# Language-biased top-two mixture-of-LoRA linear layer with a residual

A Trainium2 kernel in raw Bass, and a series of changes to it. Each change is traced through the code, then its result is given.

The kernel handles 2048 tokens as 16 tiles of 128, with three slots of `x_hi`, `x_lo`, `base_ps` and `heads_ps` used in rotation. The scalar and vector engines round fp32 operands to FP32R parts, and the vector engine subtracts to get the remainders (GPSIMD does the subtraction for x), and the tensor engine sums three products per chunk over four chunks of the contraction. One group of columns holds half of W, the LoRA heads and the router logits; the other holds the rest of W. The vector engine picks the top two experts, gates the heads and, once they have been transposed and multiplied by B into the same banks, adds x and hands the tile to the store. Every order between engines and DMA loads comes from explicit semaphore counts, most of them one increment per tile.

## The reference

~~~python
import numpy as np
import jax
import jax.numpy as jnp
def _softmax(x, axis=-1):
    return jax.nn.softmax(x, axis=axis)
def _gelu(x):
    return jax.nn.gelu(x, approximate=True)
def _silu(x):
    return jax.nn.silu(x)
def _sigmoid(x):
    return jax.nn.sigmoid(x)
def _layernorm(x, axis=-1, eps=1e-05):
    m = jnp.mean(x, axis=axis, keepdims=True)
    v = jnp.var(x, axis=axis, keepdims=True)
    return (x - m) / jnp.sqrt(v + eps)
def _scatter_add(tgt, idx, src, axis=0):
    return tgt.at[idx].add(src)
def _segment_sum(src, seg, n):
    return jax.ops.segment_sum(src, seg, n)
kernel_name = 'mk_cond_resid_d1_seqx_r8_9592f3'
def setup_inputs(seed: int=0):
    np.random.seed(seed)
    _w = jnp.asarray
    def _rec_inputs():
        import jax
        import jax.numpy as jnp
        _rk = jax.random.key(seed)
        x = -0.000125 + 0.9999 * jax.random.normal(jax.random.fold_in(_rk, 1), (64, 32, 512), jnp.float32)
        _lenS = 32 - jax.random.randint(jax.random.fold_in(_rk, 7), (64,), 0, max(1, 32 // 4) + 1, jnp.int32)
        _lenS2 = 32 - jax.random.randint(jax.random.fold_in(_rk, 8), (64,), 0, max(1, 32 // 4) + 1, jnp.int32)
        itok_B_0_7 = jax.random.randint(jax.random.fold_in(_rk, 11), (64,), 0, 8, jnp.int32)
        return (x, itok_B_0_7)
    x, itok_B_0_7 = _rec_inputs()
    def _L0_cond_setup():
        import jax, jax.numpy as jnp
        import numpy as np
        TOP_K = 2
        LANG_BIAS = 5.0
        SCALING = 32.0 / 16.0
        LANGUAGE_PAD_ID = -1
        key = jax.random.key(seed)
        ks = jax.random.split(key, 6)
        B, T, D, O, E, R = (4, 256, 512, 512, 8, 16)
        x = jax.random.normal(ks[0], (B, T, D), dtype=jnp.float32)
        language_ids = jax.random.randint(ks[1], (B,), 0, E).astype(jnp.int64)
        W = jax.random.normal(ks[2], (O, D), dtype=jnp.float32) * (1.0 / np.sqrt(D))
        Wr = jax.random.normal(ks[3], (E, D), dtype=jnp.float32) * (1.0 / np.sqrt(D))
        A = jax.random.normal(ks[4], (E, R, D), dtype=jnp.float32) * (1.0 / np.sqrt(D))
        Bm = jax.random.normal(ks[5], (O, R), dtype=jnp.float32) * 0.0
        Bm = jnp.broadcast_to(Bm, (E, O, R)) + jax.random.normal(ks[5], (E, O, R), dtype=jnp.float32) * 0.02
        return {'x': x, 'language_ids': language_ids, 'W': W, 'Wr': Wr, 'A': A, 'B': Bm}
    _L0_cond_all = _L0_cond_setup()
    _L0_cond_in = {k: v for k, v in _L0_cond_all.items() if k in ('W', 'Wr', 'A', 'B')}
    del _L0_cond_all
    return {'x': x, 'itok_B_0_7': itok_B_0_7, 'L0_cond_W': _L0_cond_in['W'], 'L0_cond_Wr': _L0_cond_in['Wr'], 'L0_cond_A': _L0_cond_in['A'], 'L0_cond_B': _L0_cond_in['B']}
def reference(x, itok_B_0_7, L0_cond_W, L0_cond_Wr, L0_cond_A, L0_cond_B):
    import jax
    import jax.numpy as jnp
    def _L0_cond_ref(x, language_ids, W, Wr, A, B):
        import jax, jax.numpy as jnp
        import numpy as np
        TOP_K = 2
        LANG_BIAS = 5.0
        SCALING = 32.0 / 16.0
        LANGUAGE_PAD_ID = -1
        base = jnp.einsum('btd,od->bto', x, W)
        E = Wr.shape[0]
        logits = jnp.einsum('btd,ed->bte', x.astype(jnp.float32), Wr.astype(jnp.float32))
        expert_targets = language_ids
        valid = expert_targets >= 0
        tgt = jnp.where(valid, expert_targets, 0)
        bias = jax.nn.one_hot(tgt, E, dtype=logits.dtype) * LANG_BIAS
        bias = jnp.where(valid[:, None], bias, 0.0)
        logits = logits + bias[:, None, :]
        topw, topi = jax.lax.top_k(logits, TOP_K)
        weights = jax.nn.softmax(topw, axis=-1)
        gates = jnp.sum(jax.nn.one_hot(topi, E, dtype=weights.dtype) * weights[..., None], axis=-2)
        gates = gates.astype(x.dtype)
        h = jnp.einsum('btd,erd->bter', x, A)
        lora_out = jnp.einsum('bter,bte,eor->bto', h, gates, B)
        return base + SCALING * lora_out
    x = x + _L0_cond_ref(x, itok_B_0_7, L0_cond_W, L0_cond_Wr, L0_cond_A, L0_cond_B)
    return x
_drawn_inputs = setup_inputs
def setup_inputs(seed=0):
    import zlib
    import numpy as np
    out = dict(_drawn_inputs(seed))
    spreads = {}
    factors = {'L0_cond_Wr': 5.002}
    for name, (base, spread) in spreads.items():
        noise = np.random.default_rng([zlib.crc32(name.encode()), seed]).standard_normal(out[name].shape)
        drawn = base * np.exp(spread * noise) if base else spread * noise
        out[name] = jnp.asarray(drawn.astype(out[name].dtype))
    for name, factor in factors.items():
        out[name] = (out[name] * factor).astype(out[name].dtype)
    return out
~~~

## The kernel

This version passes the check below.

~~~python
import concourse.bass as bass
from concourse import mybir
from contextlib import ExitStack
FP32 = mybir.dt.float32
FP32R = mybir.dt.float32r
BF16 = mybir.dt.bfloat16
I32 = mybir.dt.int32
U32 = mybir.dt.uint32
ALU = mybir.AluOpType
ACT = mybir.ActivationFunctionType
P = 128
SEQS, SEQ_LEN, D = 64, 32, 512
O = 512
E, R = 8, 16
TOKENS = SEQS * SEQ_LEN
TILES = TOKENS // P
KC = D // P
BANK = 512
ER = E * R
BASE = O // 2
REST = O - BASE
HEADS = REST + ER + E
SLOTS = 3
LANG_BIAS = 5.0
SCALING = 2.0
WARM_UP = 9
WIDTH = HEADS + BASE
FIRST = (0, 1)
FIRST_X = len(FIRST) * P
IDS = 4
GROUPS = 4
GROUPED = GROUPS * SLOTS
def cond_resid_program(nc: bass.Bass, first: bass.AP, xT: bass.AP, x: bass.AP,
                       b: bass.AP, out: bass.AP):
    ctx = ExitStack()
    with ctx:
        def sb(name, shape, dt=FP32):
            return ctx.enter_context(nc.sbuf_tensor(name, shape, dt))
        def ps(name):
            return ctx.enter_context(nc.psum_tensor(name, [P, BANK], FP32))
        def sem(name):
            return ctx.enter_context(nc.semaphore(name))
        first_sb = sb("first_sb", [P, KC, FIRST_X + IDS + WIDTH])
        xT_sb = sb("xT_sb", [P, TILES - len(FIRST), KC * P])
        x_sb = sb("x_sb", [P, TILES, D])
        out_sb = sb("out_sb", [P, TILES, O])
        w_hi = sb("w_hi", [P, KC, WIDTH], FP32R)
        w_lo = sb("w_lo", [P, KC, WIDTH], FP32R)
        b_sb = sb("b_sb", [ER, O])
        b_hi = sb("b_hi", [ER, O], FP32R)
        b_lo = sb("b_lo", [ER, O], FP32R)
        expert = sb("expert", [P, E], I32)
        bias = sb("bias", [P, E])
        ident = sb("ident", [P, P])
        x_hi = sb("x_hi", [P, SLOTS, KC * P], FP32R)
        x_lo = sb("x_lo", [P, SLOTS, KC * P], FP32R)
        gh = [sb(f"gh{s}", [P, ER]) for s in range(SLOTS)]
        ghT_hi = [sb(f"ghT_hi{s}", [ER, P], FP32R) for s in range(SLOTS)]
        ghT_lo = [sb(f"ghT_lo{s}", [ER, P], FP32R) for s in range(SLOTS)]
        logits = sb("logits", [P, E])
        top = sb("top", [P, E])
        top_at = sb("top_at", [P, E], U32)
        top_atf = sb("top_atf", [P, 2])
        e2 = sb("e2", [P, 1])
        den = sb("den", [P, 1])
        rden = sb("rden", [P, 1])
        second = sb("second", [P, E])
        gate = sb("gate", [P, E])
        base_ps = [ps(f"base_ps{s}") for s in range(SLOTS)]
        heads_ps = [ps(f"heads_ps{s}") for s in range(SLOTS)]
        ghT_ps = ps("ghT_ps")
        warm_ps = ps("warm_ps")
        x_landed = sem("x_landed")
        xT_third = sem("xT_third")
        xT_group = sem("xT_group")
        x_group = sem("x_group")
        xT_last = sem("xT_last")
        x_last = sem("x_last")
        wh_landed = sem("wh_landed")
        wb_landed = sem("wb_landed")
        chunk_landed = [sem(f"chunk_landed{k}") for k in range(1, KC)]
        b_landed = sem("b_landed")
        out_stored = sem("out_stored")
        ident_zeroed = sem("ident_zeroed")
        ident_made = sem("ident_made")
        expert_made = sem("expert_made")
        bias_made = sem("bias_made")
        wh_hi_made = sem("wh_hi_made")
        w_hi_made = sem("w_hi_made")
        w_lo_made = sem("w_lo_made")
        b_hi_made = sem("b_hi_made")
        b_lo_made = sem("b_lo_made")
        chunk_hi_made = sem("chunk_hi_made")
        chunk_lo_made = sem("chunk_lo_made")
        x_hi_made = sem("x_hi_made")
        x_lo_made = sem("x_lo_made")
        heads_done = sem("heads_done")
        base_done = sem("base_done")
        logits_made = sem("logits_made")
        top_made = sem("top_made")
        top_at_made = sem("top_at_made")
        top_atf_made = sem("top_atf_made")
        e2_made = sem("e2_made")
        den_made = sem("den_made")
        rden_made = sem("rden_made")
        second_made = sem("second_made")
        gate_made = sem("gate_made")
        gh_made = sem("gh_made")
        transposed = sem("transposed")
        ghT_hi_made = sem("ghT_hi_made")
        ghT_lo_made = sem("ghT_lo_made")
        lora_heads_done = sem("lora_heads_done")
        lora_base_done = sem("lora_base_done")
        heads_read = sem("heads_read")
        out_made = sem("out_made")
        heads_cols, base_cols, all_cols = slice(0, HEADS), slice(HEADS, WIDTH), slice(0, WIDTH)
        chunks = [slice(k * P, (k + 1) * P) for k in range(KC)]
        first_x = [first_sb[:, k, 0:FIRST_X].rearrange("p (t c) -> p t c", c=P) for k in range(KC)]
        ids_at = FIRST_X
        ids_sb = first_sb[:, 0, ids_at:ids_at + 1].bitcast(I32)
        w_sb = first_sb[:, :, FIRST_X + IDS:]
        w = first[:, :, FIRST_X + IDS:]
        block = ctx.enter_context(nc.Block())
        @block.sync
        def _(sp):
            def load(dst, src, t, n, landed):
                sp.dma_start(dst[:, bass.ds(t, n), :], src[:, bass.ds(t, n), :]).then_inc(landed, 16)
            def store(t, n):
                sp.dma_start(out[:, bass.ds(t, n), :], out_sb[:, bass.ds(t, n), :]).then_inc(out_stored, 16)
            def load_xT(t, n, landed):
                load(xT_sb, xT, t - len(FIRST), n, landed)
            sp.dma_start(first_sb[:, 0, 0:FIRST_X + IDS], first[:, 0, 0:FIRST_X + IDS]).then_inc(x_landed, 16)
            sp.dma_start(w_sb[:, 0, base_cols], w[:, 0, base_cols]).then_inc(wb_landed, 16)
            for k in range(2, KC):
                sp.dma_start(first_sb[:, k, :], first[:, k, :]).then_inc(chunk_landed[k - 1], 16)
            load_xT(2, 1, xT_third)
            sp.dma_start(b_sb[:, :], b).then_inc(b_landed, 16)
            load_xT(3, SLOTS, xT_group)
            load(x_sb, x, 0, SLOTS, x_group)
            with sp.Fori(0, GROUPS - 2) as g:
                sp.wait_ge(xT_group, 16 * g + 16)
                sp.wait_ge(x_group, 16 * g + 16)
                load_xT(SLOTS * g + 3 + SLOTS, SLOTS, xT_group)
                load(x_sb, x, SLOTS * g + SLOTS, SLOTS, x_group)
            sp.wait_ge(x_group, 16 * (GROUPS - 1))
            load(x_sb, x, GROUPED - SLOTS, SLOTS, x_group)
            load_xT(GROUPED, TILES - GROUPED, xT_last)
            load(x_sb, x, GROUPED, TILES - GROUPED, x_last)
            with sp.Fori(0, GROUPS) as g:
                sp.wait_ge(out_made, SLOTS * g + SLOTS)
                store(SLOTS * g, SLOTS)
            for t in range(GROUPED, TILES - 2):
                sp.wait_ge(out_made, t + 1)
                store(t, 1)
            for t in range(TILES - 2, TILES):
                sp.wait_ge(heads_read, t + 1)
                sp.dma_start(out[:, t, BASE:O], out_sb[:, t, BASE:O]).then_inc(out_stored, 16)
                sp.wait_ge(out_made, t + 1)
                sp.dma_start(out[:, t, 0:BASE], out_sb[:, t, 0:BASE]).then_inc(out_stored, 16)
            sp.wait_ge(out_stored, 16 * (GROUPS + TILES - 2 - GROUPED + 4))
        @block.gpsimd
        def _(pool):
            nc.gpsimd.memset(ident[:, :], 0.0).then_inc(ident_zeroed, 1)
            nc.gpsimd.iota(expert[:, :], pattern=[[1, E]], base=0, channel_multiplier=0).then_inc(expert_made, 1)
            pool.wait_ge(ident_zeroed, 1)
            nc.gpsimd.affine_select(out=ident[:, :], in_=ident[:, :], compare_op=ALU.not_equal, fill=1.0, base=0,
                                    pattern=[[-1, P]], channel_multiplier=1).then_inc(ident_made, 1)
            def x_lower(t, s):
                pool.wait_ge(x_hi_made, t - 1)
                nc.gpsimd.tensor_tensor(x_lo[:, s, :], xT_sb[:, t - len(FIRST), :], x_hi[:, s, :].bitcast(FP32),
                                        ALU.subtract).then_inc(x_lo_made, 1)
            def chunk_lower(k, tiles):
                nc.gpsimd.tensor_tensor(x_lo[:, tiles, chunks[k]], first_x[k][:, tiles, :],
                                        x_hi[:, tiles, chunks[k]].bitcast(FP32), ALU.subtract).then_inc(chunk_lo_made, 1)
            for k in range(KC):
                pool.wait_ge(chunk_hi_made, k + 1)
                if k == 1:
                    chunk_lower(k, slice(0, 1))
                    chunk_lower(k, slice(1, 2))
                else:
                    chunk_lower(k, slice(0, 2))
            pool.wait_ge(b_lo_made, 1)
            x_lower(2, 2)
            with pool.Fori(0, GROUPS) as g:
                for j in range(3, 3 + SLOTS):
                    x_lower(SLOTS * g + j, j % SLOTS)
            for t in range(3 + GROUPED, TILES):
                x_lower(t, t % SLOTS)
        @block.scalar
        def _(act):
            def chunk_upper(k):
                nc.scalar.activation(x_hi[:, 0:2, chunks[k]], first_x[k], ACT.Copy).then_inc(chunk_hi_made, 1)
            def w_upper(k, cols):
                nc.scalar.activation(w_hi[:, k, cols], w_sb[:, k, cols], ACT.Copy).then_inc(w_hi_made, 1)
            def x_upper(t, s, landed, count):
                act.wait_ge(landed, count)
                if not (isinstance(t, int) and t < SLOTS):
                    act.wait_ge(base_done, t - SLOTS + 1)
                nc.scalar.activation(x_hi[:, s, :], xT_sb[:, t - len(FIRST), :], ACT.Copy).then_inc(x_hi_made, 1)
            def ghT_upper(t, s, src=ghT_ps):
                act.wait_ge(transposed, t + 1)
                nc.scalar.activation(ghT_hi[s][:, :], src[:, 0:P], ACT.Copy).then_inc(ghT_hi_made, 1)
            def exponential(t):
                act.wait_ge(top_made, t + 1)
                nc.scalar.activation(e2[:, :], top[:, 0:1], ACT.Exp, scale=-1.0,
                                     bias=top[:, 1:2]).then_inc(e2_made, 1)
            act.dma_start(w_sb[:, 0, heads_cols], w[:, 0, heads_cols]).then_inc(wh_landed, 16)
            act.dma_start(first_sb[:, 1, :], first[:, 1, :]).then_inc(chunk_landed[0], 16)
            act.wait_ge(x_landed, 16)
            chunk_upper(0)
            act.wait_ge(wb_landed, 16)
            w_upper(0, base_cols)
            for k in range(1, KC):
                act.wait_ge(chunk_landed[k - 1], 16)
                chunk_upper(k)
                w_upper(k, base_cols if k == 1 else all_cols)
            x_upper(2, 2, xT_third, 16)
            act.wait_ge(b_landed, 16)
            nc.scalar.activation(b_hi[:, :], b_sb[:, :], ACT.Copy).then_inc(b_hi_made, 1)
            exponential(0)
            def step(t, j, landed, count):
                x_upper(t + 1, (j + 1) % SLOTS, landed, count)
                ghT_upper(t - 1, (j - 1) % SLOTS)
                exponential(t)
            exponential(1)
            ghT_upper(0, 0)
            with act.Fori(0, GROUPS - 1) as g:
                for j in range(2, 2 + SLOTS):
                    step(SLOTS * g + j, j, xT_group, 16 * g + 16)
            for t in range(GROUPED - 1, TILES - 1):
                step(t, t, xT_last, 16)
            exponential(TILES - 1)
            ghT_upper(TILES - 2, (TILES - 2) % SLOTS)
            ghT_upper(TILES - 1, (TILES - 1) % SLOTS, warm_ps)
        @block.vector
        def _(dve):
            def ghT_lower(t, s, src=ghT_ps):
                dve.wait_ge(ghT_hi_made, t + 1)
                nc.vector.tensor_tensor(ghT_lo[s][:, :], src[:, 0:P], ghT_hi[s][:, :].bitcast(FP32),
                                        ALU.subtract).then_inc(ghT_lo_made, 1)
            def best_two(t, s):
                dve.wait_ge(heads_done, t + 1)
                nc.vector.tensor_tensor(logits[:, :], heads_ps[s][:, HEADS - E:HEADS], bias[:, :],
                                        ALU.add).then_inc(logits_made, 1)
                dve.wait_ge(bias_made, 1)
                dve.wait_ge(logits_made, t + 1)
                nc.vector.max(top[:, :], logits[:, :]).then_inc(top_made, 1)
                dve.wait_ge(bias_made, 1)
                dve.wait_ge(top_made, t + 1)
                nc.vector.max_index(top_at[:, :], top[:, :], logits[:, :]).then_inc(top_at_made, 1)
                dve.wait_ge(top_at_made, t + 1)
                nc.vector.tensor_copy(top_atf[:, :], top_at[:, 0:2]).then_inc(top_atf_made, 1)
                dve.wait_ge(e2_made, t + 1)
                nc.vector.tensor_scalar(den[:, :], e2[:, :], 1.0, 1.0 / SCALING, ALU.add, ALU.mult).then_inc(den_made, 1)
            def gates(t):
                dve.wait_ge(top_atf_made, t + 1)
                nc.vector.tensor_scalar(second[:, :], expert[:, :], top_atf[:, 1:2], e2[:, :],
                                        ALU.is_equal, ALU.mult).then_inc(second_made, 1)
                dve.wait_ge(den_made, t + 1)
                nc.vector.reciprocal(rden[:, :], den[:, :]).then_inc(rden_made, 1)
                dve.wait_ge(second_made, t + 1)
                nc.vector.scalar_tensor_tensor(gate[:, :], expert[:, :], top_atf[:, 0:1], second[:, :],
                                               ALU.is_equal, ALU.add).then_inc(gate_made, 1)
            def gated(t, s):
                dve.wait_ge(rden_made, t + 1)
                dve.wait_ge(gate_made, t + 1)
                nc.vector.scalar_tensor_tensor(
                    gh[s][:, :].rearrange("p (e r) -> p e r", r=R),
                    heads_ps[s][:, REST:REST + ER].rearrange("p (e r) -> p e r", r=R), rden[:, :],
                    gate[:, :].rearrange("p (e a) -> p e a", a=1).to_broadcast([P, E, R]),
                    ALU.mult, ALU.mult).then_inc(gh_made, 1)
            def out_rest(t, s, landed, count):
                dve.wait_ge(lora_heads_done, t + 1)
                dve.wait_ge(landed, count)
                nc.vector.tensor_tensor(out_sb[:, t, BASE:O], heads_ps[s][:, 0:REST], x_sb[:, t, BASE:O],
                                        ALU.add).then_inc(heads_read, 1)
            def out_base(t, s):
                dve.wait_ge(lora_base_done, t + 1)
                nc.vector.tensor_tensor(out_sb[:, t, 0:BASE], base_ps[s][:, 0:BASE], x_sb[:, t, 0:BASE],
                                        ALU.add).then_inc(out_made, 1)
            def step(t, j, landed, count):
                s, before = j % SLOTS, (j - 1) % SLOTS
                ghT_lower(t - 1, before)
                best_two(t, s)
                gates(t)
                gated(t, s)
                out_rest(t - 1, before, landed, count)
                out_base(t - 1, before)
            def w_lower(k, cols):
                nc.vector.tensor_tensor(w_lo[:, k, cols], w_sb[:, k, cols], w_hi[:, k, cols].bitcast(FP32),
                                        ALU.subtract).then_inc(w_lo_made, 1)
            def heads_upper(k):
                nc.vector.tensor_copy(w_hi[:, k, heads_cols], w_sb[:, k, heads_cols]).then_inc(wh_hi_made, 1)
            dve.wait_ge(wh_landed, 16)
            heads_upper(0)
            dve.wait_ge(wh_hi_made, 1)
            w_lower(0, heads_cols)
            dve.wait_ge(w_hi_made, 1)
            w_lower(0, base_cols)
            dve.wait_ge(expert_made, 1)
            dve.wait_ge(x_landed, 16)
            nc.vector.tensor_scalar(bias[:, :], expert[:, :], ids_sb, LANG_BIAS, ALU.is_equal,
                                    ALU.mult).then_inc(bias_made, 1)
            dve.wait_ge(chunk_landed[0], 16)
            heads_upper(1)
            dve.wait_ge(wh_hi_made, 2)
            w_lower(1, heads_cols)
            dve.wait_ge(w_hi_made, 2)
            w_lower(1, base_cols)
            for k in range(2, KC):
                dve.wait_ge(w_hi_made, k + 1)
                w_lower(k, heads_cols)
                w_lower(k, base_cols)
            dve.wait_ge(b_hi_made, 1)
            nc.vector.tensor_tensor(b_lo[:, :], b_sb[:, :], b_hi[:, :].bitcast(FP32),
                                    ALU.subtract).then_inc(b_lo_made, 1)
            best_two(0, 0)
            gates(0)
            gated(0, 0)
            best_two(1, 1)
            ghT_lower(0, 0)
            gates(1)
            gated(1, 1)
            out_rest(0, 0, x_group, 16)
            out_base(0, 0)
            step(2, 2, x_group, 16)
            step(3, 3, x_group, 16)
            with dve.Fori(1, GROUPS) as g:
                for j in range(1, 1 + SLOTS):
                    step(SLOTS * g + j, j, x_group, 16 * g + 16)
            for t in range(GROUPED + 1, TILES - 2):
                step(t, t, x_last, 16)
            t0, t1, t2 = range(TILES - 3, TILES)
            s0, s1, s2 = t0 % SLOTS, t1 % SLOTS, t2 % SLOTS
            ghT_lower(t0, s0)
            best_two(t1, s1)
            gates(t1)
            gated(t1, s1)
            out_rest(t0, s0, x_last, 16)
            out_base(t0, s0)
            best_two(t2, s2)
            ghT_lower(t1, s1)
            gates(t2)
            gated(t2, s2)
            out_rest(t1, s1, x_last, 16)
            out_base(t1, s1)
            ghT_lower(t2, s2, warm_ps)
            out_rest(t2, s2, x_last, 16)
            out_base(t2, s2)
        @block.tensor
        def _(pe):
            def product(dst, s, cols, k, n, last_n=2):
                xs = x_lo if n == 2 else x_hi
                ws = w_lo if n == 1 else w_hi
                return nc.tensor.matmul(dst, xs[:, s, chunks[k]], ws[:, k, cols],
                                        start=(k == 0 and n == 0), stop=(k == KC - 1 and n == last_n))
            def heads_product(s, k, n, last_n=2):
                return product(heads_ps[s][:, 0:HEADS], s, heads_cols, k, n, last_n)
            def base_product(s, k, n):
                return product(base_ps[s][:, 0:BASE], s, base_cols, k, n)
            def heads(s, ks):
                for k in ks:
                    for n in range(3):
                        last = heads_product(s, k, n)
                return last
            def base(s, ks):
                for k in ks:
                    for n in range(3):
                        last = base_product(s, k, n)
                return last
            def transpose(t, s, dst=ghT_ps):
                pe.wait_ge(gh_made, t + 1)
                nc.tensor.transpose(dst[:, 0:P], gh[s][:, :], ident[:, :]).then_inc(transposed, 1)
            def lora(t, s, heads_done_only=False):
                halves = ((heads_ps[s][:, 0:REST], slice(BASE, O), lora_heads_done),
                          (base_ps[s][:, 0:BASE], slice(0, BASE), lora_base_done))
                pe.wait_ge(ghT_hi_made, t + 1)
                for bs in (b_hi, b_lo):
                    for dst, cols, _ in halves:
                        nc.tensor.matmul(dst, ghT_hi[s][:, :], bs[:, cols], start=False, stop=False,
                                         skip_group_check=True)
                pe.wait_ge(ghT_lo_made, t + 1)
                for dst, cols, done in halves:
                    last = nc.tensor.matmul(dst, ghT_lo[s][:, :], b_hi[:, cols], start=False, stop=True,
                                            skip_group_check=True)
                    if done is lora_heads_done or not heads_done_only:
                        last.then_inc(done, 1)
            def tile_ready(t):
                pe.wait_ge(x_hi_made, t - 1)
                pe.wait_ge(x_lo_made, t - 1)
                if not (isinstance(t, int) and t < SLOTS):
                    pe.wait_ge(out_made, t - SLOTS + 1)
            def step(t, j):
                s, before = j % SLOTS, (j - 1) % SLOTS
                tile_ready(t)
                heads(s, (0, 1, 2))
                transpose(t - 1, before)
                heads(s, (3,)).then_inc(heads_done, 1)
                base(s, (0, 1, 2))
                lora(t - 1, before)
                base(s, (3,)).then_inc(base_done, 1)
            ones = nc.const_aps.tensor(1.0, [P, P], BF16)
            ones_moving = nc.const_aps.tensor(1.0, [P, BANK], BF16)
            def warm(times):
                for _ in range(times):
                    nc.tensor.matmul(warm_ps[:, :], ones, ones_moving, start=True, stop=True)
            warm(WARM_UP)
            pe.wait_ge(chunk_hi_made, 1)
            pe.wait_ge(wh_hi_made, 1)
            for t in FIRST:
                heads_product(t, 0, 0)
            pe.wait_ge(w_hi_made, 1)
            for t in FIRST:
                base_product(t, 0, 0)
            pe.wait_ge(chunk_lo_made, 1)
            for t in FIRST:
                heads_product(t, 0, 2)
                base_product(t, 0, 2)
            pe.wait_ge(w_lo_made, 1)
            for t in FIRST:
                heads_product(t, 0, 1)
            pe.wait_ge(w_lo_made, 2)
            for t in FIRST:
                base_product(t, 0, 1)
            for k in range(1, KC):
                pe.wait_ge(chunk_hi_made, k + 1)
                if k == 1:
                    pe.wait_ge(wh_hi_made, 2)
                else:
                    pe.wait_ge(w_hi_made, k + 1)
                for t in FIRST:
                    heads_product(t, k, 0)
                if k == 1:
                    pe.wait_ge(w_hi_made, 2)
                for t in FIRST:
                    base_product(t, k, 0)
                if k == 1:
                    for t in FIRST:
                        pe.wait_ge(chunk_lo_made, t + 2)
                        heads_product(t, 1, 2)
                        base_product(t, 1, 2)
                else:
                    pe.wait_ge(chunk_lo_made, k + 2)
                    for t in FIRST:
                        heads_product(t, k, 2, last_n=1)
                    if k < KC - 1:
                        for t in FIRST:
                            base_product(t, k, 2)
                pe.wait_ge(w_lo_made, 2 * k + 1)
                for t in FIRST:
                    last = heads_product(t, k, 1, last_n=1)
                    if k == KC - 1:
                        last.then_inc(heads_done, 1)
                pe.wait_ge(w_lo_made, 2 * k + 2)
                for t in FIRST:
                    base_product(t, k, 1)
                    if k == KC - 1:
                        base_product(t, k, 2).then_inc(base_done, 1)
            pe.wait_ge(x_hi_made, 1)
            for k in range(KC):
                for n in range(2):
                    heads_product(2, k, n)
            pe.wait_ge(x_lo_made, 1)
            heads_product(2, 0, 2)
            pe.wait_ge(ident_made, 1)
            transpose(0, 0)
            for k in range(1, KC):
                last = heads_product(2, k, 2)
            last.then_inc(heads_done, 1)
            base(2, (0, 1))
            pe.wait_ge(b_lo_made, 1)
            lora(0, 0)
            transpose(1, 1)
            base(2, (2, 3)).then_inc(base_done, 1)
            lora(1, 1)
            step(3, 3)
            with pe.Fori(0, GROUPS - 1) as g:
                for j in range(4, 4 + SLOTS):
                    step(SLOTS * g + j, j)
            for t in range(GROUPED + 1, TILES - 2):
                step(t, t)
            t0, t1, t2 = range(TILES - 3, TILES)
            s0, s1, s2 = t0 % SLOTS, t1 % SLOTS, t2 % SLOTS
            tile_ready(t1)
            heads(s1, (0, 1, 2))
            transpose(t0, s0)
            heads(s1, (3,)).then_inc(heads_done, 1)
            tile_ready(t2)
            heads(s2, (0, 1))
            lora(t0, s0)
            heads(s2, (2, 3)).then_inc(heads_done, 1)
            transpose(t1, s1)
            base(s1, range(KC)).then_inc(base_done, 1)
            base(s2, (0,))
            lora(t1, s1)
            transpose(t2, s2, warm_ps)
            base(s2, (1, 2))
            lora(t2, s2, heads_done_only=True)
            base(s2, (3,)).then_inc(lora_base_done, 1)
def kernel(x, itok_B_0_7, L0_cond_W, L0_cond_Wr, L0_cond_A, L0_cond_B):
    import numpy as np
    import concourse.bacc as bacc
    from concourse.bass_utils import run_bass_kernel_spmd
    x, W, Wr, A, B = (np.asarray(a) for a in (x, L0_cond_W, L0_cond_Wr, L0_cond_A, L0_cond_B))
    tokens = x.reshape(P, TILES, KC, P)
    weights = np.concatenate([W[BASE:], A.reshape(ER, D), Wr, W[:BASE]]).reshape(WIDTH, KC, P).transpose(2, 1, 0)
    xT = tokens.transpose(3, 1, 2, 0)
    ahead = len(FIRST)
    first_x = xT[:, :ahead].transpose(0, 2, 1, 3).reshape(P, KC, FIRST_X)
    ids = np.asarray(itok_B_0_7).astype(np.int32).reshape(SEQS).repeat(P // SEQS).view(np.float32)
    ids = np.broadcast_to(ids.reshape(P, 1, 1), (P, KC, IDS))
    arrays = {
        "in_first": np.concatenate([first_x, ids, weights], axis=2),
        "in_xT": np.ascontiguousarray(xT[:, ahead:]).reshape(P, TILES - ahead, KC * P),
        "in_x": np.ascontiguousarray(tokens).reshape(P, TILES, D),
        "in_b": np.ascontiguousarray(B.transpose(0, 2, 1)).reshape(ER, O),
    }
    nc = bacc.Bacc("TRN2", target_bir_lowering=False, num_devices=1)
    args = [nc.dram_tensor(name, a.shape, mybir.dt.from_np(a.dtype), kind="ExternalInput").ap()
            for name, a in arrays.items()]
    args.append(nc.dram_tensor("out", (P, TILES, O), FP32, kind="ExternalOutput").ap())
    cond_resid_program(nc, *args)
    r = run_bass_kernel_spmd(nc, [arrays], core_ids=[0])
    return r.results[0]["out"].reshape(SEQS, SEQ_LEN, O)
~~~

## The check

Each version is built for the chip and then run in the instruction-level simulator with its race detector on. The run must end, and the outputs must be finite and agree with the reference within bounds. A version can fail by a data race (a PSUM bank conflict among them), a semaphore race, a deadlock, NaN or inf, wrong values, a read of memory that it has not written, or a refusal by the build. The simulator fills memory that was never written with NaN and refuses most reads of bytes that still belong to an earlier tile.

## Change 1, to the kernel above

~~~diff
--- before.py
+++ after.py
@@ -346,7 +346,8 @@
             out_base(t1, s1)
             ghT_lower(t2, s2, warm_ps)
             out_rest(t2, s2, x_last, 16)
-            out_base(t2, s2)
+            dve.wait_ge(lora_base_done, t2 + 1)
+            nc.vector.tensor_copy(out_sb[:, t2, 0:BASE], base_ps[s2][:, 0:BASE]).then_inc(out_made, 1)
         @block.tensor
         def _(pe):
             def product(dst, s, cols, k, n, last_n=2):
~~~

The last tile's `out_base` is replaced by a wait on `lora_base_done` and a `tensor_copy` of `base_ps[s2]` into `out_sb`. Two things are to be checked: whether `base_ps[s2]` already holds the tile's share of `x_sb` when it is copied, and whether `lora_base_done` reaches `t2 + 1` only after every matmul into `base_ps[s2]` has finished.

`t2` is 15 and `s2` is 0. For tile 15 the tensor engine writes into `base_ps[0]` the twelve products of `base(s2, (0,))`, `base(s2, (1, 2))` and `base(s2, (3,))`, the first with `start=True`, and the three matmuls of `lora(t2, s2, heads_done_only=True)`. The host packs `W[:BASE]` with no identity added. `x_sb` is read only by `out_rest`, for columns `BASE:O`, and by `out_base`, which tile 15 no longer calls. The residual for columns 0 to 255 is never added.

`lora` raises `lora_base_done` once for each of tiles 0 to 14. For tile 15 `heads_done_only=True` withholds it, and the last matmul of `base(s2, (3,))` makes it 16, which is `t2 + 1`. Matmuls complete in program order, so all fifteen are finished by then.

The copy is well ordered, but it stores W·x plus the LoRA term where the reference has x added to that. In 128 tokens, 256 columns are short by x itself, whose spread is near 1, so these values disagree.

Verdict: it gives wrong values.

Result: the version gave wrong values.

~~~text
output 0 (64, 32, 512): relative error 1.243e-01 (under 2e-2 is asked for); farthest at (43, 15, 79): -1.0295196771621704 for -5.189621925354004
~~~

## Change 2, to the kernel above

~~~diff
--- before.py
+++ after.py
@@ -113,6 +113,8 @@
         lora_base_done = sem("lora_base_done")
         heads_read = sem("heads_read")
         out_made = sem("out_made")
+        last_x_placed = sem("last_x_placed")
+        last_right_made = sem("last_right_made")
         heads_cols, base_cols, all_cols = slice(0, HEADS), slice(HEADS, WIDTH), slice(0, WIDTH)
         chunks = [slice(k * P, (k + 1) * P) for k in range(KC)]
         first_x = [first_sb[:, k, 0:FIRST_X].rearrange("p (t c) -> p t c", c=P) for k in range(KC)]
@@ -156,6 +158,8 @@
                 sp.wait_ge(heads_read, t + 1)
                 sp.dma_start(out[:, t, BASE:O], out_sb[:, t, BASE:O]).then_inc(out_stored, 16)
                 sp.wait_ge(out_made, t + 1)
+                if t == TILES - 1:
+                    sp.wait_ge(last_right_made, 1)
                 sp.dma_start(out[:, t, 0:BASE], out_sb[:, t, 0:BASE]).then_inc(out_stored, 16)
             sp.wait_ge(out_stored, 16 * (GROUPS + TILES - 2 - GROUPED + 4))
         @block.gpsimd
@@ -229,9 +233,17 @@
                     step(SLOTS * g + j, j, xT_group, 16 * g + 16)
             for t in range(GROUPED - 1, TILES - 1):
                 step(t, t, xT_last, 16)
-            exponential(TILES - 1)
-            ghT_upper(TILES - 2, (TILES - 2) % SLOTS)
-            ghT_upper(TILES - 1, (TILES - 1) % SLOTS, warm_ps)
+            last = TILES - 1
+            act.wait_ge(x_last, 16)
+            act.wait_ge(out_made, last - SLOTS + 1)
+            nc.scalar.activation(base_ps[last % SLOTS][:, 0:BASE], x_sb[:, last, 0:BASE],
+                                 ACT.Copy).then_inc(last_x_placed, 1)
+            exponential(last)
+            ghT_upper(last - 1, (last - 1) % SLOTS)
+            ghT_upper(last, last % SLOTS, warm_ps)
+            act.wait_ge(lora_base_done, last + 1)
+            nc.scalar.activation(out_sb[:, last, BASE // 2:BASE], base_ps[last % SLOTS][:, BASE // 2:BASE],
+                                 ACT.Copy).then_inc(last_right_made, 1)
         @block.vector
         def _(dve):
             def ghT_lower(t, s, src=ghT_ps):
@@ -346,7 +358,8 @@
             out_base(t1, s1)
             ghT_lower(t2, s2, warm_ps)
             out_rest(t2, s2, x_last, 16)
-            out_base(t2, s2)
+            dve.wait_ge(lora_base_done, t2 + 1)
+            nc.vector.tensor_copy(out_sb[:, t2, 0:BASE // 2], base_ps[s2][:, 0:BASE // 2]).then_inc(out_made, 1)
         @block.tensor
         def _(pe):
             def product(dst, s, cols, k, n, last_n=2):
@@ -367,6 +380,13 @@
                 for k in ks:
                     for n in range(3):
                         last = base_product(s, k, n)
+                return last
+            def base_onto_x(s, ks):
+                for k in ks:
+                    for n in range(3):
+                        last = nc.tensor.matmul(base_ps[s][:, 0:BASE], (x_lo if n == 2 else x_hi)[:, s, chunks[k]],
+                                                (w_lo if n == 1 else w_hi)[:, k, base_cols], start=False,
+                                                stop=(k == KC - 1 and n == 2), skip_group_check=True)
                 return last
             def transpose(t, s, dst=ghT_ps):
                 pe.wait_ge(gh_made, t + 1)
@@ -491,12 +511,13 @@
             heads(s2, (2, 3)).then_inc(heads_done, 1)
             transpose(t1, s1)
             base(s1, range(KC)).then_inc(base_done, 1)
-            base(s2, (0,))
+            pe.wait_ge(last_x_placed, 1)
+            base_onto_x(s2, (0,))
             lora(t1, s1)
             transpose(t2, s2, warm_ps)
-            base(s2, (1, 2))
+            base_onto_x(s2, (1, 2))
             lora(t2, s2, heads_done_only=True)
-            base(s2, (3,)).then_inc(lora_base_done, 1)
+            base_onto_x(s2, (3,)).then_inc(lora_base_done, 1)
 def kernel(x, itok_B_0_7, L0_cond_W, L0_cond_Wr, L0_cond_A, L0_cond_B):
     import numpy as np
     import concourse.bacc as bacc
~~~

The last tile's x is copied into `base_ps` before matmuls that accumulate onto it, and the scalar and vector engines each evacuate half the columns. Two things are to be checked: whether the two engines' reads of the one `base_ps` bank are kept apart in time, and whether the written-bits of columns `0:BASE` are set when `base_onto_x` starts with `start=False`.

The vector engine copies `base_ps[s2][:, 0:BASE // 2]` after `dve.wait_ge(lora_base_done, t2 + 1)`. The scalar engine copies columns 128 to 255 after `act.wait_ge(lora_base_done, last + 1)`. Both wait for 16, and both tensors are `base_ps[0]`: 512 FP32 columns, one 2 KiB bank, on all 128 partitions. Neither engine waits for the other's copy; `out_made` at 16 and `last_right_made` are awaited only by the sync engine. The tensor engine's last matmul therefore opens both reads at once. The Trainium skill, "PSUM — Partial Sum Buffer", forbids two engines in one bank and quadrant together, reads included and disjoint columns included.

Tile 12 last used slot 0. Its `base_product` with `k == 0 and n == 0` cleared the bank's written-bits and set those of columns 0 to 255, and no `start=True` matmul reaches that bank afterwards. The scalar engine's write of x leaves bits alone, so `base_onto_x` does accumulate onto x.

The sum is right, but its two unordered readers race on the `base_ps[0]` bank.

Verdict: it fails with a data race.

Result: the version failed with a data race.

~~~text
PsumBankConflict: PSUM bank conflict (core 0): Activation READ(base_ps0) and the earlier DVE READ(base_ps0) both use PSUM bank 0, partitions 0-31, and nothing orders them: the earlier instruction is DVE instruction #204 and engine Activation is only synchronized with DVE instructions through #202. Two engines may not access one 2048-byte PSUM bank within the same 32-partition quadrant at the same time, reads included and whether or not their bytes overlap (here partitions 0-127 on DVE and 0-127 on Activation): the bank is one single-ported RAM per partition and the hardware does not arbitrate. On trn2 the NEFF runs to completion and NRT reports TRAINIUM_NC_ERROR_TYPE_PSUM_COLLISION (NRT_EXEC_COMPLETED_WITH_ERR, code 1004), a colliding read can return corrupted data and a colliding Activation or DVE write is mostly dropped; measured for every pairing of a PE write, an Activation read or write and a DVE read or write in one block, clean across quadrants and across banks. Order the two with a semaphore wait, or put them on different banks. (neuron-cc's scheduler fences such pairs, in a pass concourse does not run; Tile serializes the accesses to each PSUM bank.)
[cut]
~~~

## Change 3, to the kernel above

~~~diff
--- before.py
+++ after.py
@@ -113,6 +113,7 @@
         lora_base_done = sem("lora_base_done")
         heads_read = sem("heads_read")
         out_made = sem("out_made")
+        last_x_placed = sem("last_x_placed")
         heads_cols, base_cols, all_cols = slice(0, HEADS), slice(HEADS, WIDTH), slice(0, WIDTH)
         chunks = [slice(k * P, (k + 1) * P) for k in range(KC)]
         first_x = [first_sb[:, k, 0:FIRST_X].rearrange("p (t c) -> p t c", c=P) for k in range(KC)]
@@ -229,9 +230,14 @@
                     step(SLOTS * g + j, j, xT_group, 16 * g + 16)
             for t in range(GROUPED - 1, TILES - 1):
                 step(t, t, xT_last, 16)
-            exponential(TILES - 1)
-            ghT_upper(TILES - 2, (TILES - 2) % SLOTS)
-            ghT_upper(TILES - 1, (TILES - 1) % SLOTS, warm_ps)
+            last = TILES - 1
+            act.wait_ge(x_last, 16)
+            act.wait_ge(out_made, last - SLOTS + 1)
+            nc.scalar.activation(base_ps[last % SLOTS][:, 0:BASE], x_sb[:, last, 0:BASE],
+                                 ACT.Copy).then_inc(last_x_placed, 1)
+            exponential(last)
+            ghT_upper(last - 1, (last - 1) % SLOTS)
+            ghT_upper(last, last % SLOTS, warm_ps)
         @block.vector
         def _(dve):
             def ghT_lower(t, s, src=ghT_ps):
@@ -346,7 +352,8 @@
             out_base(t1, s1)
             ghT_lower(t2, s2, warm_ps)
             out_rest(t2, s2, x_last, 16)
-            out_base(t2, s2)
+            dve.wait_ge(lora_base_done, t2 + 1)
+            nc.vector.tensor_copy(out_sb[:, t2, 0:BASE], base_ps[s2][:, 0:BASE]).then_inc(out_made, 1)
         @block.tensor
         def _(pe):
             def product(dst, s, cols, k, n, last_n=2):
@@ -367,6 +374,13 @@
                 for k in ks:
                     for n in range(3):
                         last = base_product(s, k, n)
+                return last
+            def base_onto_x(s, ks):
+                for k in ks:
+                    for n in range(3):
+                        last = nc.tensor.matmul(base_ps[s][:, 0:BASE], (x_lo if n == 2 else x_hi)[:, s, chunks[k]],
+                                                (w_lo if n == 1 else w_hi)[:, k, base_cols], start=False,
+                                                stop=(k == KC - 1 and n == 2), skip_group_check=True)
                 return last
             def transpose(t, s, dst=ghT_ps):
                 pe.wait_ge(gh_made, t + 1)
@@ -491,12 +505,13 @@
             heads(s2, (2, 3)).then_inc(heads_done, 1)
             transpose(t1, s1)
             base(s1, range(KC)).then_inc(base_done, 1)
-            base(s2, (0,))
+            pe.wait_ge(last_x_placed, 1)
+            base_onto_x(s2, (0,))
             lora(t1, s1)
             transpose(t2, s2, warm_ps)
-            base(s2, (1, 2))
+            base_onto_x(s2, (1, 2))
             lora(t2, s2, heads_done_only=True)
-            base(s2, (3,)).then_inc(lora_base_done, 1)
+            base_onto_x(s2, (3,)).then_inc(lora_base_done, 1)
 def kernel(x, itok_B_0_7, L0_cond_W, L0_cond_Wr, L0_cond_A, L0_cond_B):
     import numpy as np
     import concourse.bacc as bacc
~~~

The last tile's x is copied into `base_ps` by the scalar engine, `base_onto_x` accumulates there, and a plain copy evacuates the sum. Two things are to be checked: whether the written-bits of columns `0:BASE` are set when the first `start=False` matmul arrives, and whether the waits on `out_made` and `last_x_placed` order the copy after the slot's earlier reader and before that matmul.

The eight PSUM tensors are 2 KiB per partition, one bank each. In `base_ps[0]` the last `start=True` matmul before tile 15 is tile 12's `base_product` at k = 0, n = 0, which sets the written-bits of columns 0 to 255. Tiles 13 and 14 use slots 1 and 2. The Trainium skill, "PSUM — Partial Sum Buffer", says that scalar-engine writes change no bits and that a matmul without the first flag adds where the bit is set. The twelve matmuls of `base_onto_x` and the three of `lora` therefore all add to x.

`act.wait_ge(out_made, last - SLOTS + 1)` waits for 13, which `out_base` of tile 12 reaches, itself after `lora_base_done` 13; `base_ps[0]` then has no earlier reader or writer left. `x_last` covers tiles 12 to 15 of `x_sb`. Reaching 13 needs from the scalar engine nothing later than `ghT_upper(12)` and `exponential(13)`, both issued earlier, so no circle forms. `last_x_placed` holds back the first matmul. The last one raises `lora_base_done` to 16, and the copy then takes x, W·x and LoRA together.

Verdict: it passes the check.

Result: the version passed the check.

## Change 4, on top of change 3

~~~diff
--- before.py
+++ after.py
@@ -78,6 +78,7 @@
         x_last = sem("x_last")
         wh_landed = sem("wh_landed")
         wb_landed = sem("wb_landed")
+        wb1_landed = sem("wb1_landed")
         chunk_landed = [sem(f"chunk_landed{k}") for k in range(1, KC)]
         b_landed = sem("b_landed")
         out_stored = sem("out_stored")
@@ -132,6 +133,7 @@
                 load(xT_sb, xT, t - len(FIRST), n, landed)
             sp.dma_start(first_sb[:, 0, 0:FIRST_X + IDS], first[:, 0, 0:FIRST_X + IDS]).then_inc(x_landed, 16)
             sp.dma_start(w_sb[:, 0, base_cols], w[:, 0, base_cols]).then_inc(wb_landed, 16)
+            sp.dma_start(w_sb[:, 1, base_cols], w[:, 1, base_cols]).then_inc(wb1_landed, 16)
             for k in range(2, KC):
                 sp.dma_start(first_sb[:, k, :], first[:, k, :]).then_inc(chunk_landed[k - 1], 16)
             load_xT(2, 1, xT_third)
@@ -206,7 +208,8 @@
                 nc.scalar.activation(e2[:, :], top[:, 0:1], ACT.Exp, scale=-1.0,
                                      bias=top[:, 1:2]).then_inc(e2_made, 1)
             act.dma_start(w_sb[:, 0, heads_cols], w[:, 0, heads_cols]).then_inc(wh_landed, 16)
-            act.dma_start(first_sb[:, 1, :], first[:, 1, :]).then_inc(chunk_landed[0], 16)
+            act.dma_start(first_sb[:, 1, 0:FIRST_X + IDS + HEADS],
+                          first[:, 1, 0:FIRST_X + IDS + HEADS]).then_inc(chunk_landed[0], 16)
             act.wait_ge(x_landed, 16)
             chunk_upper(0)
             act.wait_ge(wb_landed, 16)
@@ -214,7 +217,11 @@
             for k in range(1, KC):
                 act.wait_ge(chunk_landed[k - 1], 16)
                 chunk_upper(k)
-                w_upper(k, base_cols if k == 1 else all_cols)
+                if k == 1:
+                    act.wait_ge(wb1_landed, 16)
+                    w_upper(k, base_cols)
+                else:
+                    w_upper(k, all_cols)
             x_upper(2, 2, xT_third, 16)
             act.wait_ge(b_landed, 16)
             nc.scalar.activation(b_hi[:, :], b_sb[:, :], ACT.Copy).then_inc(b_hi_made, 1)
@@ -419,20 +426,22 @@
                 for _ in range(times):
                     nc.tensor.matmul(warm_ps[:, :], ones, ones_moving, start=True, stop=True)
             warm(WARM_UP)
+            pe.wait_ge(x_landed, 16)
+            pe.wait_ge(wh_landed, 16)
+            nc.tensor.matmul(heads_ps[0][:, 0:HEADS], first_x[0][:, 0, :], w_sb[:, 0, heads_cols],
+                             start=True, stop=False)
             pe.wait_ge(chunk_hi_made, 1)
             pe.wait_ge(wh_hi_made, 1)
-            for t in FIRST:
-                heads_product(t, 0, 0)
+            heads_product(1, 0, 0)
             pe.wait_ge(w_hi_made, 1)
             for t in FIRST:
                 base_product(t, 0, 0)
             pe.wait_ge(chunk_lo_made, 1)
             for t in FIRST:
-                heads_product(t, 0, 2)
                 base_product(t, 0, 2)
+            heads_product(1, 0, 2)
             pe.wait_ge(w_lo_made, 1)
-            for t in FIRST:
-                heads_product(t, 0, 1)
+            heads_product(1, 0, 1)
             pe.wait_ge(w_lo_made, 2)
             for t in FIRST:
                 base_product(t, 0, 1)
~~~

Chunk 1's base weights get their own load, and tile 0's three chunk-0 heads products become one matmul on the unsplit `first_sb` operands. Two things are to be checked: whether every reader of chunk 1's base columns in `w_sb` is ordered after `wb1_landed`, and whether the single matmul gives `heads_ps[0]` chunk 0's full product with operands landed and the group opened.

The scalar engine's load of chunk 1 now ends at `FIRST_X + IDS + HEADS`, column 652 of `first_sb`, where `w_sb[:, 1, base_cols]` begins; the new sync load brings the remaining 256 columns. Two instructions read them. `w_upper(1, base_cols)` follows `act.wait_ge(wb1_landed, 16)`. `w_lower(1, base_cols)` on the vector engine follows `dve.wait_ge(w_hi_made, 2)`, and the second increment of `w_hi_made` is that same `w_upper`. `chunk_upper(1)` and `heads_upper(1)` read x and heads columns, which `chunk_landed[0]` still covers. Every reader is ordered after its load.

The single matmul takes `first_x[0][:, 0, :]` and `w_sb[:, 0, heads_cols]`, both whole FP32, after `x_landed` and `wh_landed` reach 16. All three of tile 0's `heads_product` calls for k = 0 are gone, so the unsplit product is counted once. It has `start=True`, which opens `heads_ps[0]`; tile 0's later products have k of 1 to 3 and accumulate. Tile 1 keeps its three chunk-0 products, n = 0, 2 and 1, each behind its own wait.

Verdict: it passes the check.

Result: the version passed the check.

## Change 5, on top of change 4

~~~diff
--- before.py
+++ after.py
@@ -23,7 +23,7 @@
 SLOTS = 3
 LANG_BIAS = 5.0
 SCALING = 2.0
-WARM_UP = 9
+WARM_UP = 7
 WIDTH = HEADS + BASE
 FIRST = (0, 1)
 FIRST_X = len(FIRST) * P
@@ -426,13 +426,10 @@
                 for _ in range(times):
                     nc.tensor.matmul(warm_ps[:, :], ones, ones_moving, start=True, stop=True)
             warm(WARM_UP)
-            pe.wait_ge(x_landed, 16)
-            pe.wait_ge(wh_landed, 16)
-            nc.tensor.matmul(heads_ps[0][:, 0:HEADS], first_x[0][:, 0, :], w_sb[:, 0, heads_cols],
-                             start=True, stop=False)
             pe.wait_ge(chunk_hi_made, 1)
             pe.wait_ge(wh_hi_made, 1)
-            heads_product(1, 0, 0)
+            for t in FIRST:
+                heads_product(t, 0, 0)
             pe.wait_ge(w_hi_made, 1)
             for t in FIRST:
                 base_product(t, 0, 0)
~~~

Tile 0's unsplit chunk-0 heads matmul gives way to `heads_product(t, 0, 0)` for both first tiles, and `WARM_UP` drops to 7. Two things are to be checked: whether `heads_ps[0]` receives every chunk-0 product that the output bounds require, and whether the waits on `chunk_hi_made` and `wh_hi_made` cover the operands of both tiles' products.

For chunk 0, tile 0's heads now get `heads_product(0, 0, 0)` alone, since the n = 2 and n = 1 lines, `heads_product(1, 0, 2)` and `heads_product(1, 0, 1)`, name tile 1. x_lo·w_hi and x_hi·w_lo are missing there. Both are rounding residues, small fractions of x_hi·w_hi, in one chunk of four and 128 of 2048 tokens. They shift columns 256 to 511 slightly. In the logits, spread over several units by the factor 5.002, they can change the chosen pair only among experts nearly tied for second place. That swaps LoRA terms of about 0.16 times a gate of at most one half, against outputs near 1.4. The bounds do not need the missing products.

`chunk_upper(0)` writes `x_hi[:, 0:2, chunks[0]]` in one activation, so `chunk_hi_made` at 1 covers both tiles. `heads_upper(0)` raises `wh_hi_made` to 1 with all of `w_hi[:, 0, heads_cols]` written. Each product has `start=True` and opens its own bank. `WARM_UP` changes only matmuls into `warm_ps`, which are read by nobody before the last transpose replaces them.

Verdict: it passes the check.

Result: the version passed the check.

## Change 6, on top of change 4

~~~diff
--- before.py
+++ after.py
@@ -23,7 +23,7 @@
 SLOTS = 3
 LANG_BIAS = 5.0
 SCALING = 2.0
-WARM_UP = 9
+WARM_UP = 7
 WIDTH = HEADS + BASE
 FIRST = (0, 1)
 FIRST_X = len(FIRST) * P
@@ -86,6 +86,8 @@
         ident_made = sem("ident_made")
         expert_made = sem("expert_made")
         bias_made = sem("bias_made")
+        wb0_hi_made = sem("wb0_hi_made")
+        w0_lo_made = sem("w0_lo_made")
         wh_hi_made = sem("wh_hi_made")
         w_hi_made = sem("w_hi_made")
         w_lo_made = sem("w_lo_made")
@@ -212,8 +214,6 @@
                           first[:, 1, 0:FIRST_X + IDS + HEADS]).then_inc(chunk_landed[0], 16)
             act.wait_ge(x_landed, 16)
             chunk_upper(0)
-            act.wait_ge(wb_landed, 16)
-            w_upper(0, base_cols)
             for k in range(1, KC):
                 act.wait_ge(chunk_landed[k - 1], 16)
                 chunk_upper(k)
@@ -304,24 +304,23 @@
                                         ALU.subtract).then_inc(w_lo_made, 1)
             def heads_upper(k):
                 nc.vector.tensor_copy(w_hi[:, k, heads_cols], w_sb[:, k, heads_cols]).then_inc(wh_hi_made, 1)
-            dve.wait_ge(wh_landed, 16)
-            heads_upper(0)
-            dve.wait_ge(wh_hi_made, 1)
-            w_lower(0, heads_cols)
-            dve.wait_ge(w_hi_made, 1)
-            w_lower(0, base_cols)
+            dve.wait_ge(wb_landed, 16)
+            nc.vector.tensor_copy(w_hi[:, 0, base_cols], w_sb[:, 0, base_cols]).then_inc(wb0_hi_made, 1)
+            dve.wait_ge(wb0_hi_made, 1)
+            nc.vector.tensor_tensor(w_lo[:, 0, base_cols], w_sb[:, 0, base_cols], w_hi[:, 0, base_cols].bitcast(FP32),
+                                    ALU.subtract).then_inc(w0_lo_made, 1)
             dve.wait_ge(expert_made, 1)
             dve.wait_ge(x_landed, 16)
             nc.vector.tensor_scalar(bias[:, :], expert[:, :], ids_sb, LANG_BIAS, ALU.is_equal,
                                     ALU.mult).then_inc(bias_made, 1)
             dve.wait_ge(chunk_landed[0], 16)
             heads_upper(1)
-            dve.wait_ge(wh_hi_made, 2)
+            dve.wait_ge(wh_hi_made, 1)
             w_lower(1, heads_cols)
-            dve.wait_ge(w_hi_made, 2)
+            dve.wait_ge(w_hi_made, 1)
             w_lower(1, base_cols)
             for k in range(2, KC):
-                dve.wait_ge(w_hi_made, k + 1)
+                dve.wait_ge(w_hi_made, k)
                 w_lower(k, heads_cols)
                 w_lower(k, base_cols)
             dve.wait_ge(b_hi_made, 1)
@@ -428,33 +427,29 @@
             warm(WARM_UP)
             pe.wait_ge(x_landed, 16)
             pe.wait_ge(wh_landed, 16)
-            nc.tensor.matmul(heads_ps[0][:, 0:HEADS], first_x[0][:, 0, :], w_sb[:, 0, heads_cols],
-                             start=True, stop=False)
+            for t in FIRST:
+                nc.tensor.matmul(heads_ps[t][:, 0:HEADS], first_x[0][:, t, :], w_sb[:, 0, heads_cols],
+                                 start=True, stop=False)
             pe.wait_ge(chunk_hi_made, 1)
-            pe.wait_ge(wh_hi_made, 1)
-            heads_product(1, 0, 0)
-            pe.wait_ge(w_hi_made, 1)
+            pe.wait_ge(wb0_hi_made, 1)
             for t in FIRST:
                 base_product(t, 0, 0)
             pe.wait_ge(chunk_lo_made, 1)
             for t in FIRST:
                 base_product(t, 0, 2)
-            heads_product(1, 0, 2)
-            pe.wait_ge(w_lo_made, 1)
-            heads_product(1, 0, 1)
-            pe.wait_ge(w_lo_made, 2)
+            pe.wait_ge(w0_lo_made, 1)
             for t in FIRST:
                 base_product(t, 0, 1)
             for k in range(1, KC):
                 pe.wait_ge(chunk_hi_made, k + 1)
                 if k == 1:
-                    pe.wait_ge(wh_hi_made, 2)
+                    pe.wait_ge(wh_hi_made, 1)
                 else:
-                    pe.wait_ge(w_hi_made, k + 1)
+                    pe.wait_ge(w_hi_made, k)
                 for t in FIRST:
                     heads_product(t, k, 0)
                 if k == 1:
-                    pe.wait_ge(w_hi_made, 2)
+                    pe.wait_ge(w_hi_made, 1)
                 for t in FIRST:
                     base_product(t, k, 0)
                 if k == 1:
@@ -469,12 +464,12 @@
                     if k < KC - 1:
                         for t in FIRST:
                             base_product(t, k, 2)
-                pe.wait_ge(w_lo_made, 2 * k + 1)
+                pe.wait_ge(w_lo_made, 2 * k - 1)
                 for t in FIRST:
                     last = heads_product(t, k, 1, last_n=1)
                     if k == KC - 1:
                         last.then_inc(heads_done, 1)
-                pe.wait_ge(w_lo_made, 2 * k + 2)
+                pe.wait_ge(w_lo_made, 2 * k)
                 for t in FIRST:
                     base_product(t, k, 1)
                     if k == KC - 1:
~~~

Both first tiles take chunk 0's heads product from unsplit operands, the vector engine splits chunk 0's base weights alone, and the semaphore counts are renumbered. Two things are to be checked: whether chunk 0's heads columns of `w_hi` and `w_lo` are written before `heads_product(2, 0, n)` reads them, and whether each new count on `w_hi_made`, `w_lo_made` and `wh_hi_made` names the intended write.

In the version it starts from, `heads_upper(0)` and `w_lower(0, heads_cols)` are the only writers of chunk 0's heads columns in `w_hi` and `w_lo`. The diff deletes both. For chunk 0 the vector engine now writes `base_cols` alone, and the scalar engine's `w_upper` runs for k = 1 to 3. Tiles 0 and 1 need neither part, because they multiply `first_x[0]` by `w_sb[:, 0, heads_cols]`. Tile 2 does: after `pe.wait_ge(x_hi_made, 1)` its loop opens with `heads_product(2, 0, 0)`, which reads `w_hi[:, 0, 0:392]`. Nothing has written those columns.

`w_upper` raises `w_hi_made` to 1, 2, 3 for chunks 1, 2, 3. `w_lower` raises `w_lo_made` to 1 through 6, matched by `2 * k - 1` and `2 * k`. `heads_upper(1)` alone raises `wh_hi_made`, to 1. Each count names its write, so the tensor engine reaches tile 2.

`heads_product(2, 0, 1)` would read unwritten `w_lo` columns as well, but n = 0 is issued first, so the kernel breaks on the read of `w_hi`.

Verdict: it reads memory that it has not written, or goes out of bounds.

Result: the version read memory that it had not written, or went out of bounds.

~~~text
RuntimeError: Attempt to read data for sbuf tensor w_hi (id: 10) accessed memory that's uninitialized
~~~

## Change 7, on top of change 4

~~~diff
--- before.py
+++ after.py
@@ -23,7 +23,7 @@
 SLOTS = 3
 LANG_BIAS = 5.0
 SCALING = 2.0
-WARM_UP = 9
+WARM_UP = 7
 WIDTH = HEADS + BASE
 FIRST = (0, 1)
 FIRST_X = len(FIRST) * P
@@ -86,6 +86,9 @@
         ident_made = sem("ident_made")
         expert_made = sem("expert_made")
         bias_made = sem("bias_made")
+        wb0_hi_made = sem("wb0_hi_made")
+        w0_lo_made = sem("w0_lo_made")
+        wh0_lo_made = sem("wh0_lo_made")
         wh_hi_made = sem("wh_hi_made")
         w_hi_made = sem("w_hi_made")
         w_lo_made = sem("w_lo_made")
@@ -212,8 +215,6 @@
                           first[:, 1, 0:FIRST_X + IDS + HEADS]).then_inc(chunk_landed[0], 16)
             act.wait_ge(x_landed, 16)
             chunk_upper(0)
-            act.wait_ge(wb_landed, 16)
-            w_upper(0, base_cols)
             for k in range(1, KC):
                 act.wait_ge(chunk_landed[k - 1], 16)
                 chunk_upper(k)
@@ -304,24 +305,27 @@
                                         ALU.subtract).then_inc(w_lo_made, 1)
             def heads_upper(k):
                 nc.vector.tensor_copy(w_hi[:, k, heads_cols], w_sb[:, k, heads_cols]).then_inc(wh_hi_made, 1)
-            dve.wait_ge(wh_landed, 16)
-            heads_upper(0)
-            dve.wait_ge(wh_hi_made, 1)
-            w_lower(0, heads_cols)
-            dve.wait_ge(w_hi_made, 1)
-            w_lower(0, base_cols)
+            dve.wait_ge(wb_landed, 16)
+            nc.vector.tensor_copy(w_hi[:, 0, base_cols], w_sb[:, 0, base_cols]).then_inc(wb0_hi_made, 1)
+            dve.wait_ge(wb0_hi_made, 1)
+            nc.vector.tensor_tensor(w_lo[:, 0, base_cols], w_sb[:, 0, base_cols], w_hi[:, 0, base_cols].bitcast(FP32),
+                                    ALU.subtract).then_inc(w0_lo_made, 1)
             dve.wait_ge(expert_made, 1)
             dve.wait_ge(x_landed, 16)
             nc.vector.tensor_scalar(bias[:, :], expert[:, :], ids_sb, LANG_BIAS, ALU.is_equal,
                                     ALU.mult).then_inc(bias_made, 1)
             dve.wait_ge(chunk_landed[0], 16)
             heads_upper(1)
+            dve.wait_ge(wh_hi_made, 1)
+            w_lower(1, heads_cols)
+            dve.wait_ge(w_hi_made, 1)
+            w_lower(1, base_cols)
+            heads_upper(0)
             dve.wait_ge(wh_hi_made, 2)
-            w_lower(1, heads_cols)
-            dve.wait_ge(w_hi_made, 2)
-            w_lower(1, base_cols)
+            nc.vector.tensor_tensor(w_lo[:, 0, heads_cols], w_sb[:, 0, heads_cols],
+                                    w_hi[:, 0, heads_cols].bitcast(FP32), ALU.subtract).then_inc(wh0_lo_made, 1)
             for k in range(2, KC):
-                dve.wait_ge(w_hi_made, k + 1)
+                dve.wait_ge(w_hi_made, k)
                 w_lower(k, heads_cols)
                 w_lower(k, base_cols)
             dve.wait_ge(b_hi_made, 1)
@@ -428,33 +432,29 @@
             warm(WARM_UP)
             pe.wait_ge(x_landed, 16)
             pe.wait_ge(wh_landed, 16)
-            nc.tensor.matmul(heads_ps[0][:, 0:HEADS], first_x[0][:, 0, :], w_sb[:, 0, heads_cols],
-                             start=True, stop=False)
+            for t in FIRST:
+                nc.tensor.matmul(heads_ps[t][:, 0:HEADS], first_x[0][:, t, :], w_sb[:, 0, heads_cols],
+                                 start=True, stop=False)
             pe.wait_ge(chunk_hi_made, 1)
-            pe.wait_ge(wh_hi_made, 1)
-            heads_product(1, 0, 0)
-            pe.wait_ge(w_hi_made, 1)
+            pe.wait_ge(wb0_hi_made, 1)
             for t in FIRST:
                 base_product(t, 0, 0)
             pe.wait_ge(chunk_lo_made, 1)
             for t in FIRST:
                 base_product(t, 0, 2)
-            heads_product(1, 0, 2)
-            pe.wait_ge(w_lo_made, 1)
-            heads_product(1, 0, 1)
-            pe.wait_ge(w_lo_made, 2)
+            pe.wait_ge(w0_lo_made, 1)
             for t in FIRST:
                 base_product(t, 0, 1)
             for k in range(1, KC):
                 pe.wait_ge(chunk_hi_made, k + 1)
                 if k == 1:
-                    pe.wait_ge(wh_hi_made, 2)
+                    pe.wait_ge(wh_hi_made, 1)
                 else:
-                    pe.wait_ge(w_hi_made, k + 1)
+                    pe.wait_ge(w_hi_made, k)
                 for t in FIRST:
                     heads_product(t, k, 0)
                 if k == 1:
-                    pe.wait_ge(w_hi_made, 2)
+                    pe.wait_ge(w_hi_made, 1)
                 for t in FIRST:
                     base_product(t, k, 0)
                 if k == 1:
@@ -469,17 +469,18 @@
                     if k < KC - 1:
                         for t in FIRST:
                             base_product(t, k, 2)
-                pe.wait_ge(w_lo_made, 2 * k + 1)
+                pe.wait_ge(w_lo_made, 2 * k - 1)
                 for t in FIRST:
                     last = heads_product(t, k, 1, last_n=1)
                     if k == KC - 1:
                         last.then_inc(heads_done, 1)
-                pe.wait_ge(w_lo_made, 2 * k + 2)
+                pe.wait_ge(w_lo_made, 2 * k)
                 for t in FIRST:
                     base_product(t, k, 1)
                     if k == KC - 1:
                         base_product(t, k, 2).then_inc(base_done, 1)
             pe.wait_ge(x_hi_made, 1)
+            pe.wait_ge(wh0_lo_made, 1)
             for k in range(KC):
                 for n in range(2):
                     heads_product(2, k, n)
~~~

Both first tiles take chunk 0's heads product from unsplit operands, and the vector engine splits chunk 0's heads weights later, signalled by `wh0_lo_made`. Two things are to be checked: whether each renumbered wait on `wh_hi_made`, `w_hi_made` and `w_lo_made` covers the part its reader uses, and whether `heads_upper(0)` reads `w_sb` only after the load that signals `wh_landed` is complete.

`heads_upper(1)` raises `wh_hi_made` to 1 and `heads_upper(0)` raises it to 2. The vector engine waits for 1 before `w_lower(1, heads_cols)` and for 2 before chunk 0's subtraction; the tensor engine's chunk-1 wait needs 1. `w_upper` runs for chunks 1 to 3, so `w_hi_made` at `k` names chunk k, and `w_lower` brings `w_lo_made` to `2 * k - 1` for heads and `2 * k` for base columns. `wh0_lo_made` follows both chunk-0 heads parts, and tile 2 waits for it. Every count names the write its reader uses.

No wait on `wh_landed` stands before `heads_upper(0)`, but `dve.wait_ge(chunk_landed[0], 16)` does. The scalar engine issues both loads, the one for `wh_landed` first, and each moves 128 partitions over all 16 DMA engines. The Trainium skill, "DMA: Bandwidth & Descriptors", says that each engine consumes its ring in order and that its semaphore increment lands only after all its earlier writes. The full 16 on `chunk_landed[0]` therefore means that the heads weights are in `w_sb`.

Verdict: it passes the check.

Result: the version passed the check.
